# A change to a kernel

A Trainium2 kernel in raw Bass. Each change is traced through the code before it is run; then its result is given, and at the end why.

## The inputs

From the reference program:

~~~python
kernel_name = 'mk_xattn_ffn_d2_seqx_r4_9ff374'
~~~

The reference program's inputs, by name, type and shape:

~~~text
x: float32 [2, 512, 1024]
ctx_4096: float32 [2, 1024, 1024]
mask_BxSxS2_ff0: float32 [2, 512, 1024]
L0_xattn_x1_scale: float32 [1]
L0_xattn_x1_zp: float32 [1]
L0_xattn_x2_scale: float32 [1]
L0_xattn_x2_zp: float32 [1]
L0_ffn_W: float32 [1024, 1024]
L0_ffn_b: float32 [1024]
L0_ffn_A: float32 [8, 16, 1024]
L0_ffn_B: float32 [8, 1024, 16]
L0_ffn_router_W: float32 [8, 1024]
L0_ffn_router_b: float32 [8]
L1_xattn_wq: float32 [1024, 4096]
L1_xattn_wk: float32 [1024, 1024]
L1_xattn_wv: float32 [1024, 1024]
L1_xattn_wo: float32 [4096, 1024]
L1_ffn_W_up: float32 [1024, 1024]
L1_ffn_gate_w: float32 [4, 1024]
L1_ffn_expert_bias: float32 [4]
L1_ffn_lora_A: float32 [4, 8, 1024]
L1_ffn_lora_B: float32 [4, 1024, 8]
~~~

## The kernel

This version passes the check below. Parts that the changes do not touch are left out, as marked.

~~~python
from contextlib import ExitStack
import concourse.bass as bass
from concourse import mybir
F32 = mybir.dt.float32
F32R = mybir.dt.float32r
BF16 = mybir.dt.bfloat16
ALU = mybir.AluOpType
ACT = mybir.ActivationFunctionType
AX = mybir.AxisListType.X
MAGIC = 12582912.0
EPS = 1e-5
LOWEST = -3.4028234663852886e38
SP, PE, DV, AC, PO = "sync", "tensor", "vector", "scalar", "gpsimd"
class Queues:
    def __init__(self, nc, ctx):
        self.nc, self.ctx = nc, ctx
        self.q = {e: [] for e in (SP, PE, DV, AC, PO)}
        self.sems, self.count = {}, {}
    def op(self, eng, fn, w=(), s=None, inc=1):
        for name, value in w:
            self.q[eng].append((name, value, None))
        if s is None:
            self.q[eng].append((None, 0, fn))
            return None
        if s not in self.sems:
            self.sems[s] = self.ctx.enter_context(self.nc.semaphore(s))
            self.count[s] = 0
        self.count[s] += inc
        sem = self.sems[s]
        self.q[eng].append((None, 0, lambda e: fn(e).then_inc(sem, inc)))
        return (s, self.count[s])
    def dma(self, dst, src, w=(), s=None, eng=SP):
        return self.op(eng, lambda e: e.dma_start(dst, src), w, s, 16)
    def emit(self, eng, e):
        seen = {}
        for name, value, fn in self.q[eng]:
            if fn is not None:
                fn(e)
            elif seen.get(name, 0) < value:
                seen[name] = value
                e.wait_ge(self.sems[name], value)
def fl(ap):
    return ap.rearrange("p a b -> p (a b)")
def f32(ap):
    return ap.bitcast(F32)
def build(nc, A, out):
    with ExitStack() as ctx:
        build_in(nc, ctx, A, out)
def build_in(nc, ctx, A, out):
    Q = Queues(nc, ctx)
    op, dma = Q.op, Q.dma
    def alloc(stack, name, shape, dt=F32):
        return stack.enter_context(nc.sbuf_tensor(name, shape, dt))
    ps = ctx.enter_context(nc.psum_tensor("ps", [128, 8, 512], F32))
    k_d = nc.dram_tensor("k_scratch", [16, 128, 2, 1024], F32, kind="Internal").ap()
    v_d = nc.dram_tensor("v_scratch", [16, 128, 2, 1024], F32, kind="Internal").ap()
    h_d = nc.dram_tensor("h_scratch", [2, 128, 8, 2, 512], F32, kind="Internal").ap()
    x2_d = nc.dram_tensor("x2_scratch", [8, 128, 1024], F32, kind="Internal").ap()
    x3_d = nc.dram_tensor("x3_scratch", [8, 128, 1024], F32, kind="Internal").ap()
    def bank(b):
        return ps[:, b, :]
    def pair(b):
        return fl(ps[:, b:b + 2, :])
    def copy_hi(dst, src, w, s):
        return op(AC, lambda e: e.copy(dst, src), w, s)
    def sub_lo(eng, dst, src, hi, w, s):
        return op(eng, lambda e: e.tensor_tensor(dst, src, f32(hi), ALU.subtract), w, s)
    def tt(dst, a, b, o, w, s, eng=DV):
        return op(eng, lambda e: e.tensor_tensor(dst, a, b, o), w, s)
    def tsc(dst, a, s1, s2, o1, o2, w, s):
        if o2 is None:
            return op(DV, lambda e: e.tensor_scalar(dst, a, s1, None, o1), w, s)
        return op(DV, lambda e: e.tensor_scalar(dst, a, s1, s2, o1, o2), w, s)
    def stt(dst, a, sc, b, o1, o2, w, s):
        return op(DV, lambda e: e.scalar_tensor_tensor(out=dst, in0=a, scalar=sc, in1=b, op0=o1, op1=o2), w, s)
    def mm(dst, l, r, start, stop, w=(), s=None):
        return op(PE, lambda e: e.matmul(dst, l, r, start=start, stop=stop), w, s)
    def mm3(dst, lh, ll, rh, rl, start, stop, w=(), s=None):
        mm(dst, ll, rh, start, False, w)
        mm(dst, lh, rl, False, False)
        return mm(dst, lh, rh, False, stop, (), s)
    def transpose(dst, src, ident, w=(), s=None):
        return op(PE, lambda e: e.transpose(dst, src, ident), w, s)
# ... lines 84 to 100 left out
        return tsc(dst, x, c[:, 12:13], c[:, 19:20], ALU.subtract, ALU.mult, [t] + wdst, s)
    def rope(src, cos, sin, u, t, w, wu, s):
        tt(u, src, cos, ALU.mult, w + wu, None)
        tt(t[0:64], src[64:128], sin[64:128], ALU.mult, (), None)
        return tt(t[64:128], src[0:64], sin[0:64], ALU.mult, (), s)
    NR = 3
    one = ExitStack()
    x_lo = alloc(one, "x_lo", [128, 4, 1024])
    raw = alloc(one, "raw", [128, NR, 1024])
    spare = alloc(one, "spare", [128, 2, 1024], F32R)
    x_hi = alloc(one, "x_hi", [128, 4, 1024])
    slots = alloc(one, "slots", [128, 8, 2, 1024], F32R)
    wh = alloc(one, "wh", [128, 2, 1024], F32R)
    wl = alloc(one, "wl", [128, 2, 1024], F32R)
    cosk = alloc(one, "cosk", [128, 1024])
    sink = alloc(one, "sink", [128, 1024])
    u_sb = alloc(one, "u_sb", [128, 2, 512])
    t_sb = alloc(one, "t_sb", [128, 512])
    khl = alloc(one, "khl", [128, 2, 2, 512], F32R)
    ctab = alloc(one, "ctab", [128, 1024])
    tmp = alloc(one, "tmp", [128, 3, 1024])
    ts_sb = alloc(one, "ts_sb", [128, 2, 512], F32R)
    l0 = ExitStack()
    identb = alloc(l0, "identb", [128, 128], BF16)
    onesb = alloc(l0, "onesb", [128, 128], BF16)
    bq = alloc(l0, "bq", [128, 8, 1024], BF16)
    a1T = alloc(l0, "a1T", [128, 8, 512], BF16)
    a_sb = alloc(l0, "a_sb", [128, 2, 1024], BF16)
    l0.close()
    h2 = ExitStack()
    h2h = alloc(h2, "h2h", [128, 8, 512], F32R)
    h2l = alloc(h2, "h2l", [128, 8, 512], F32R)
    h2.close()
    one.close()
    two = ExitStack()
    hTa = alloc(two, "hTa", [128, 4, 2, 512], F32R)
    wqh = alloc(two, "wqh", [128, 3, 512], F32R)
    wql = alloc(two, "wql", [128, 3, 512], F32R)
    araw = alloc(two, "araw", [128, 4, 512])
    hTb = alloc(two, "hTb", [128, 4, 2, 512], F32R)
    ksb = alloc(two, "ksb", [128, 2, 2, 1024], F32R)
    mask = alloc(two, "mask", [128, 4, 1024])
    psb = alloc(two, "psb", [128, 3, 1024])
    qsb = alloc(two, "qsb", [128, 2, 2, 512], F32R)
    pth = alloc(two, "pth", [128, 8, 512], F32R)
    ptl = alloc(two, "ptl", [128, 8, 512], F32R)
    vsb = alloc(two, "vsb", [128, 2, 1024], F32R)
    cosq = alloc(two, "cosq", [128, 512])
    sinq = alloc(two, "sinq", [128, 512])
    osb = alloc(two, "osb", [128, 2, 2, 2, 512], F32R)
    woh = alloc(two, "woh", [128, 2, 2, 512], F32R)
    wol = alloc(two, "wol", [128, 2, 2, 512], F32R)
    ua = alloc(two, "ua", [128, 512])
    ta = alloc(two, "ta", [128, 512])
    rb = alloc(two, "rb", [128, 512])
    xa = alloc(two, "xa", [128, 4, 1024])
    st = alloc(two, "st", [128, 4, 16])
    two.close()
    three = ExitStack()
    upa = alloc(three, "upa", [128, 2, 2, 1024], F32R)
    upb = alloc(three, "upb", [128, 1, 2, 1024], F32R)
    ag_raw = alloc(three, "ag_raw", [128, 288])
    agh = alloc(three, "agh", [128, 8, 36], F32R)
    agl = alloc(three, "agl", [128, 8, 36], F32R)
    alloc(three, "pad0", [128, 160])
    raw3 = alloc(three, "raw3", [128, 2, 1024])
    upc = alloc(three, "upc", [128, 2, 2, 1024], F32R)
    upd = alloc(three, "upd", [128, 1, 2, 1024], F32R)
    h4 = alloc(three, "h4", [128, 2, 1024])
    x3 = alloc(three, "x3", [128, 3, 1024])
    lbr = alloc(three, "lbr", [128, 1024])
    h4h = alloc(three, "h4h", [128, 2, 8, 128], F32R)
    h4l = alloc(three, "h4l", [128, 2, 8, 128], F32R)
    alloc(three, "pad1", [128, 1024])
    upe = alloc(three, "upe", [128, 2, 2, 1024], F32R)
    lbh = alloc(three, "lbh", [128, 1024], F32R)
    lbl = alloc(three, "lbl", [128, 1024], F32R)
    y = alloc(three, "y", [128, 2, 1024])
    zs = alloc(three, "zs", [128, 2, 128])
    zth = alloc(three, "zth", [128, 2, 128], F32R)
    ztl = alloc(three, "ztl", [128, 2, 128], F32R)
    g_sb = alloc(three, "g_sb", [128, 2, 32])
    eb = alloc(three, "eb", [128, 8])
    three.close()
    def x_tile(i):
        return x_lo[:, i, :] if i < 4 else x_hi[:, i - 4, :]
    def slot(i, hl):
        s = i % 9
        if s == 6:
            return spare[:, hl, :]
        return slots[:, s if s < 6 else s - 1, hl, :]
    free = {}
    def fr(key):
        return list(free.get(key, []))
    raws = [(r, []) for r in range(NR)]
    def load_split(src, hi, lo, w, eng=PO):
        r, wr = raws.pop(0)
        d = dma(raw[:, r, :], src, wr, f"d_raw{r}")
        h = copy_hi(hi, raw[:, r, :], [d] + w, "a_hi")
        l = sub_lo(eng, lo, raw[:, r, :], hi, [h] + w, "p_lo" if eng == PO else "v_lo")
        raws.append((r, [l]))
        return [h, l]
    tok_c = {}
    def load_c(i, eng=PO):
        src = A["ctxT"][i // 8, i % 8] if i < 16 else A["W"][i - 16]
        tok_c[i] = load_split(src, slot(i, 0), slot(i, 1), fr(("c", i % 9)), eng)
    units = [(b, g, kind) for b in range(2) for g in range(8) for kind in "kv"]
    tok_w = {}
    def load_w(n, eng=PO):
        if n < 32:
            b, g, kind = units[n]
            src = A["wk" if kind == "k" else "wv"][g]
        else:
            src = A["loraA"] if n == 32 else A["loraB"]
        tok_w[n] = load_split(src, wh[:, n % 2, :], wl[:, n % 2, :], fr(("w", n % 2)), eng)
    load_w(0)
    load_c(0, DV)
    load_w(1)
    for k in range(1, 8):
        load_c(k, DV if k % 2 else PO)
    t_cos = [dma(cosk[:, :], A["cosk"], (), "d_cosk"), dma(sink[:, :], A["sink"], (), "d_sink")]
    t_id = dma(identf[:, :], A["identf"], (), "d_identf")
    t_idb = [dma(identb[:, :], A["identb"], (), "d_identb"), dma(onesb[:, :], A["onesb"], (), "d_onesb")]
    t_sc = dma(scal[:, 0:4], A["scal"], (), "d_scal")
    t_x = {}
    for i in range(8):
        t_x[i] = [dma(x_tile(i), A["x"][i], (), f"d_x{i}")]
    tsc(scal[:, 6:7], scal[:, 1:2], -1.0, 128.0, ALU.mult, ALU.add, [t_sc], None)
    tsc(scal[:, 7:8], scal[:, 3:4], -1.0, 128.0, ALU.mult, ALU.add, (), None)
    op(DV, lambda e: e.reciprocal(scal[:, 4:5], scal[:, 0:1]))
    op(DV, lambda e: e.reciprocal(scal[:, 5:6], scal[:, 2:3]))
    t_s = tt(scal[:, 8:9], scal[:, 0:1], scal[:, 2:3], ALU.mult, (), "v_scal")
    t_s = tsc(scal[:, 9:10], scal[:, 6:7], scal[:, 7:8], 1024.0, ALU.mult, ALU.mult, [t_s], "v_scal")
    kv_n = [0]
    tok_kd, tok_vd = {}, {}
    late = []
    def kv_products(group):
        banks = [(kv_n[0] + j) % 4 for j in range(len(group))]
        last = {}
        for k in range(8):
            for j, (n, half) in enumerate(group):
                b, bk = units[n][0], banks[j]
                c = b * 8 + k
                rh = slot(c, 0)[:, half * 512:half * 512 + 512]
                rl = slot(c, 1)[:, half * 512:half * 512 + 512]
                lh, ll = wh[:, n % 2, k * 128:k * 128 + 128], wl[:, n % 2, k * 128:k * 128 + 128]
                end = n % 16 == 15 and half == 1
                last[j] = mm3(bank(bk), lh, ll, rh, rl, k == 0, k == 7,
                              tok_w[n] + tok_c[c] + (fr(("b", bk)) if k == 0 else []),
                              "t_kv" if k == 7 or end else None)
                if end:
                    free[("c", c % 9)] = [last[j]]
        for j, (n, half) in enumerate(group):
            free[("w", n % 2)] = [last[j]]
        return [(n, half, banks[j], last[j]) for j, (n, half) in enumerate(group)]
    stores = []
    def store(dst, o, w, toks):
        def issue():
            td = dma(dst, f32(khl[:, o, :, :]), w, f"d_khl{o}")
            free[("khl", o)] = [td]
            toks.append(td)
        stores.append(issue)
    def issue_stores():
        while stores:
            stores.pop(0)()
    def kv_store(n, half, bk, t):
        b, g, kind = units[n]
        o = kv_n[0] % 2
        kv_n[0] += 1
        u = u_sb[:, o, :]
        if kind == "k":
            cs = slice(half * 512, half * 512 + 512)
            tr = rope(bank(bk), cosk[:, cs], sink[:, cs], u, t_sb[:, :], [t] + t_cos + fr("t"), fr(("u", o)), "v_kr")
            free[("b", bk)] = [tr]
            tu = tt(u, u, t_sb[:, :], ALU.add, [tr], "p_ku", eng=PO)
            free["t"] = [tu]
            th = copy_hi(khl[:, o, 0, :], u, [tu] + fr(("khl", o)), "a_khi")
            tl = sub_lo(PO, khl[:, o, 1, :], u, khl[:, o, 0, :], [th] + fr(("khl", o)), "p_klo")
            free[("u", o)] = [tl]
            store(k_d[b * 8 + g, :, :, cs], o, [th, tl], tok_kd.setdefault(b * 8 + g, []))
            return
        tu = op(AC, lambda e: e.copy(u, bank(bk)), [t] + fr(("u", o)), "a_vt")
        free[("b", bk)] = [tu]
        def finish():
            for j in range(4):
                t2 = transpose(ps[:, 6, j * 128:j * 128 + 128], u[:, j * 128:j * 128 + 128], identf[:, :],
                               [tu, t_id] + fr(("b", 6)), "t_vtr" if j == 3 else None)
            free[("u", o)] = [t2]
            th = copy_hi(khl[:, o, 0, :], bank(6), [t2] + fr(("khl", o)), "a_khi")
            tl = sub_lo(DV, khl[:, o, 1, :], bank(6), khl[:, o, 0, :], [th] + fr(("khl", o)), "v_klo")
            free[("b", 6)] = [tl]
            store(v_d[b * 8 + g, :, :, half * 512:half * 512 + 512], o, [th, tl], tok_vd.setdefault(b * 8 + g, []))
        late.append(finish)
    temps = [(tmp[:, k, :], []) for k in range(3)]
    def take():
        return temps.pop(0)
    def give(t, toks):
        temps.append((t, toks))
    R = small[:, 0:8]
    def quantise(q, src, rs, z, dst, w, wd, s):
        t = tsc(q, src, scal[:, rs:rs + 1], scal[:, z:z + 1], ALU.mult, ALU.add, w, "v_q")
        t2 = tsc(q, q, MAGIC, MAGIC, ALU.add, ALU.max, [t], "v_q")
        t3 = tsc(dst, q, MAGIC + 255.0, -(MAGIC + 128.0), ALU.min, ALU.add, [t2] + wd, s)
        return t, t3
    tok_a1T, tok_bq = [], {}
    n_a = [0]
    def background_x(b):
        pend = []
        for i in range(4):
            tile = b * 4 + i
            h, wh_ = take()
            th = layernorm(x_tile(tile), h, t_x[tile], wh_, "v_h")
            yield
            while pend:
                pend.pop(0)()
            a = n_a[0] % 2
            n_a[0] += 1
            av = a_sb[:, a, :]
            _, ta_ = quantise(h, h, 4, 1, av, [th, t_s], fr(("a", a)), "v_a")
            give(h, [ta_])
            t = op(AC, lambda e, av=av, tile=tile: e.activation(av, av, ACT.Copy, accum_out=R[:, tile:tile + 1]),
                   [ta_], "a_rs")
            tsc(R[:, tile:tile + 1], R[:, tile:tile + 1], scal[:, 7:8], None, ALU.mult, None, [t], "v_rs")
            def turn(i=i, a=a, t=t):
                pb = bank(7).bitcast(BF16)
                for k8 in range(8):
                    t2 = transpose(pb[:, k8 * 128:k8 * 128 + 128], a_sb[:, a, k8 * 128:k8 * 128 + 128], identb[:, :],
                                   [t] + t_idb + fr(("b", 7)), "t_atr" if k8 == 7 else None)
                free[("a", a)] = [t2]
                t2 = op(AC, lambda e: e.copy(a1T[:, :, i * 128:i * 128 + 128],
                                             pb.rearrange("p (k t) -> p k t", k=8)),
                        [t2] + fr("a1T"), "a_a1T")
                free[("b", 7)] = [t2]
                tok_a1T.append(t2)
            pend.append(turn)
            yield
        while pend:
            pend.pop(0)()
    def background_c(b):
        def load(k):
            r, wr = raws.pop(0)
            return r, dma(raw[:, r, :], A["ctx"][b, k], wr, f"d_raw{r}")
        ahead = load(0)
        yield
        for k in range(8):
            r, d = ahead
            if k < 7:
                ahead = load(k + 1)
            _, tq = quantise(raw[:, r, :], raw[:, r, :], 5, 3, bq[:, k, :], [d, t_s], fr("bq"), "v_bq")
            raws.append((r, [tq]))
            tok_bq[k] = tq
            yield
    def l0_product(b):
        w = list(tok_a1T) + list(tok_bq.values()) + t_idb
        for nh in range(2):
            for k in range(8):
                t = mm(bank(4 + nh), onesb[:, :], bq[:, k, nh * 512:nh * 512 + 512], k == 0, k == 7,
                       w + fr(("b", 4 + nh)), "t_l0" if k == 7 else None)
            t_c = tsc(ctab[:, nh * 512:nh * 512 + 512], bank(4 + nh), scal[:, 6:7], scal[:, 9:10], ALU.mult, ALU.add,
                      [t], "v_ctab")
            free[("b", 4 + nh)] = [t_c]
        for n in range(8):
            i, nh = n // 2, n % 2
            tile, bk = b * 4 + i, 4 + n % 2
            for k in range(8):
                t = mm(bank(bk), a1T[:, k, i * 128:i * 128 + 128], bq[:, k, nh * 512:nh * 512 + 512],
                       k == 0, k == 7, fr(("b", bk)), "t_l0" if k == 7 else None)
            q, wq_ = take()
            xs = x_tile(tile)[:, nh * 512:nh * 512 + 512]
            t2 = stt(q[:, 0:512], bank(bk), R[:, tile:tile + 1], ctab[:, nh * 512:nh * 512 + 512], ALU.add, ALU.add,
                     [t, t_c] + wq_, "v_l0")
            free[("b", bk)] = [t2]
            t3 = stt(xs, q[:, 0:512], scal[:, 8:9], xs, ALU.mult, ALU.add, [t2], "v_l0")
            give(q, [t3])
            t_x[tile] = [t3]
        free["bq"] = free["a1T"] = [t]
        tok_a1T.clear()
        free["ctab"] = [t2]
        return t
    def finish_late():
        while late:
            late.pop(0)()
    def run_kv(ns, bx, bc=iter(())):
        ns = list(ns)
        if ns[0] % 16 == 0:
            groups = [[(ns[0], 0), (ns[0], 1), (ns[1], 0), (ns[1], 1)]]
            ns = ns[2:]
        else:
            groups = []
        groups += [[(n, half)] for n in ns for half in range(2)]
        for group in groups:
            if len(group) == 1 and group[0][1] == 0 and group[0][0] + 1 not in tok_w:
                load_w(group[0][0] + 1)
            issue_stores()
            done = kv_products(group)
            if len(group) > 1:
                load_w(group[-1][0] + 1, DV)
            while late:
                late.pop(0)()
            for u in done:
                if len(done) > 1:
                    finish_late()
                    issue_stores()
                kv_store(*u)
                next(bc if units[u[0]][2] == "k" else bx, None)
        for rest in (bc, bx):
            for _ in rest:
                pass
    run_kv(range(0, 16), background_x(0), background_c(0))
    load_w(17)
    for k in range(8):
        load_c(8 + k)
    finish_late()
    l0_product(0)
    run_kv(range(16, 24), background_x(1), background_c(1))
    finish_late()
    t_l0 = l0_product(1)
    w_h2 = [t_l0]
    t_bias = dma(ctab[:, :], A["bias"], fr("ctab"), "d_bias")
    t_rt = [dma(small[:, 64:128], A["rw"], (), "d_rw"), dma(small[:, 40:56], A["rb"], (), "d_rb")]
    tok_h2, tok_ts = {}, {}
    def ffn_norm(tile):
        h, w = take()
        t = layernorm(x_tile(tile), h, t_x[tile], w, "v_h")
        t_x[tile] = [tt(x_tile(tile), x_tile(tile), ctab[:, :], ALU.add, [t, t_bias], "p_xb", eng=PO)]
        return h, t
    def tile_transposes(h, t):
        for j in range(8):
            t2 = transpose(ps[:, 4 + j // 4, (j % 4) * 128:(j % 4) * 128 + 128], h[:, j * 128:j * 128 + 128],
                           identf[:, :], [t, t_id] + (fr(("b", 4)) + fr(("b", 5)) if j == 0 else []),
                           "t_htr" if j == 7 else None)
        give(h, [t2])
        return t2
    def ffn_transposes(tile, h, t):
        i = tile % 4
        t2 = tile_transposes(h, t)
        dst = h2h[:, :, i * 128:i * 128 + 128]
        src = pair(4).rearrange("p (k t) -> p k t", k=8)
        w = w_h2 + fr(("h2", i))
        th = copy_hi(dst, src, [t2] + w, "a_h2")
        tl = sub_lo(DV, h2l[:, :, i * 128:i * 128 + 128], src, dst, [th] + w, "v_h2")
        free[("b", 4)] = free[("b", 5)] = [tl]
        tok_h2[i] = [th, tl]
    def router(b):
        w = [x for v in tok_h2.values() for x in v]
        op(DV, lambda e: e.tensor_reduce(small[:, 8:16], f32(h2h[:, :, 179:511]), AX, ALU.add), w)
        t = op(DV, lambda e: e.tensor_reduce(small[:, 16:24], f32(h2l[:, :, 179:511]), AX, ALU.add), (), "v_rt")
        t = tt(small[:, 8:16], small[:, 8:16], small[:, 16:24], ALU.add, [t], "v_rt")
        qbc, wq_ = take()
        t_q = op(DV, lambda e: e.tensor_copy(qbc.rearrange("p (k m) -> p k m", k=8),
                                             small[:, 8:16].unsqueeze(2).broadcast_to([128, 8, 128])),
                 [t] + wq_, "v_rt")
        def end():
            for k in range(8):
                t2 = mm(ps[:, 6, 0:8], qbc[:, k * 128:k * 128 + 128], small[:, 64 + k * 8:72 + k * 8], k == 0, k == 7,
# ... lines 456 to 490 left out
    for half in range(2):
        issue_stores()
        done = kv_products([(31, half)])
        finish_late()
        kv_store(*done[0])
    t_kv_end = done[0][3]
    temps.append((cosk[:, :], [("v_kr", Q.count["v_kr"])]))
    for i in range(17, 19):
        load_c(i)
    load_w(33)
    def lora_t(b):
        for k in range(8):
            t = mm3(bank(7), wh[:, 0, k * 128:k * 128 + 128], wl[:, 0, k * 128:k * 128 + 128], h2h[:, k, :],
                    h2l[:, k, :], k == 0, k == 7,
                    tok_w[32] + [x for v in tok_h2.values() for x in v] + (fr(("b", 7)) if k == 0 else []),
                    "t_lt" if k == 7 else None)
        return t
    def lora_scale(b, t):
        u = u_sb[:, 0, :]
        t2 = tsc(u, bank(7), small[:, 37 + b:38 + b], None, ALU.mult, None, [t, tok_r[b]] + fr(("u", 0)), "v_ts")
        free[("b", 7)] = [t2]
        w = fr("ts")
        th = copy_hi(ts_sb[:, 0, :], u, [t2] + w, "a_ts")
        tl = sub_lo(DV, ts_sb[:, 1, :], u, ts_sb[:, 0, :], [th] + w, "v_tl")
        free[("u", 0)] = [tl]
        tok_ts[b] = [th, tl]
    tok_x2, tok_hd = {}, {}
    def ffn_main(i, k, nh, bk):
        return mm3(bank(bk), h2h[:, k, i * 128:i * 128 + 128], h2l[:, k, i * 128:i * 128 + 128],
                   slot(16 + k, 0)[:, nh * 512:nh * 512 + 512], slot(16 + k, 1)[:, nh * 512:nh * 512 + 512],
                   k == 0, False, tok_c[16 + k] + tok_h2[i] + (fr(("b", bk)) if k == 0 else []),
                   "t_fm" if k == 7 else None)
    def ffn_half(i, nh, bk):
        for k in range(8):
            t = ffn_main(i, k, nh, bk)
        if nh:
            free[("h2", i)] = [t]
    def ffn_end(b, i, bks):
        tile = b * 4 + i
        x = x_tile(tile)
        for nh in range(2):
            t = mm3(bank(bks[nh]), ts_sb[:, 0, i * 128:i * 128 + 128], ts_sb[:, 1, i * 128:i * 128 + 128],
                    wh[:, 1, nh * 512:nh * 512 + 512], wl[:, 1, nh * 512:nh * 512 + 512], False, True,
                    tok_w[33] + tok_ts[b], "t_fl")
            xs = x[:, nh * 512:nh * 512 + 512]
            t2 = tt(xs, bank(bks[nh]), xs, ALU.add, [t] + t_x[tile], "v_x2")
            free[("b", bks[nh])] = [t2]
        free["ts"] = [t]
        tok_x2[tile] = dma(x2_d[tile], x, [t2], f"d_x{tile}")
        h, w = take()
        t = layernorm(x, h, [t2], w, "v_h")
        held[("h3", tile)] = (h, t)
        return t
    def h3_out(tile):
        b, i = tile // 4, tile % 4
        t2 = tile_transposes(*held[("h3", tile)])
        for j in range(2):
            th = copy_hi(khl[:, j, 0, :], bank(4 + j), [t2] + fr(("khl", j)), "a_khi")
            tl = sub_lo(DV, khl[:, j, 1, :], bank(4 + j), khl[:, j, 0, :], [th], "v_klo")
            free[("b", 4 + j)] = [tl]
            for hl in range(2):
                td = dma(h_d[b, :, 4 * j:4 * j + 4, hl, i * 128:i * 128 + 128],
                         f32(khl[:, j, hl, :]).rearrange("p (k t) -> p k t", k=4), [tl, th], f"d_khl{j}")
            free[("khl", j)] = [td]
            tok_hd.setdefault(b, []).append(td)
    t = lora_t(0)
    issue_stores()
    finish_late()
    issue_stores()
    lora_scale(0, t)
    for i in range(19, 24):
# ... lines 562 to 591 left out
    lora_scale(1, t_lt)
    edge_x = [tok_x2[i] for i in range(4)] + [t_n3]
    edge_raw = [t for _, w in raws for t in w]
    tok_wq, tok_wo, tok_q, tok_h3 = {}, {}, {}, {}
    n_ar = [0]
    for r in range(4):
        free[("ar", r)] = [t_kv_end]
    for r in range(3):
        free[("wq", r)] = edge_raw
    def load_split2(src, hi, lo, w):
        r = n_ar[0] % 4
        n_ar[0] += 1
        d = dma(araw[:, r, :], src, fr(("ar", r)), f"d_ar{r}")
        h = copy_hi(hi, araw[:, r, :], [d] + w, "a_whi")
        l = sub_lo(PO, lo, araw[:, r, :], hi, [h] + w, "p_wlo")
        free[("ar", r)] = [l]
        return [h, l]
    def load_wq(n):
        if n >= 128:
            return
        head, half = (n // 2) % 32, n % 2
        sl = n % 3
        tok_wq[n] = load_split2(A["wq"][head, :, half * 512:half * 512 + 512], wqh[:, sl, :], wql[:, sl, :],
                                fr(("wq", sl)))
    def hT(k, hl):
        return hTa[:, k, hl, :] if k < 4 else hTb[:, k - 4, hl, :]
    def load_h(b, w, wt):
        dst = hTa[:, 2 * w:2 * w + 2, :, :] if w < 2 else hTb[:, 2 * w - 4:2 * w - 2, :, :]
        tok_h3[(b, w)] = dma(f32(dst), h_d[b, :, 2 * w:2 * w + 2, :, :], tok_hd[b] + wt, f"d_h{w}")
    ffn_end(1, 0, [0, 1])
    load_h(0, 0, edge_x)
    load_wq(0)
    ffn_half(1, 1, 3)
    h3_out(4)
    ffn_end(1, 1, [2, 3])
    load_h(0, 1, edge_x)
    load_wq(1)
    ffn_half(2, 0, 0)
    h3_out(5)
    ffn_half(2, 1, 1)
    ffn_end(1, 2, [0, 1])
    load_wq(2)
    ffn_half(3, 0, 2)
    h3_out(6)
    ffn_half(3, 1, 3)
    ffn_end(1, 3, [2, 3])
    edge = [("t_fl", Q.count["t_fl"]), ("v_klo", Q.count["v_klo"]), ("v_h2", Q.count["v_h2"]),
            ("v_tl", Q.count["v_tl"]), ("v_h", Q.count["v_h"]), ("p_klo", Q.count["p_klo"]),
            ("p_xb", Q.count["p_xb"]), ("a_khi", Q.count["a_khi"])]
    edge += [tok_x2[i] for i in range(8)]
    def load_wo(q):
        j, nh = (q - 2) // 2, q % 2
        if q < 2 or j >= 32:
            return
        tok_wo[q] = []
        for i in range(2):
            head = (2 * j + i) % 32
            tok_wo[q] += load_split2(A["wo"][head, :, nh * 512:nh * 512 + 512], woh[:, nh, i, :], wol[:, nh, i, :],
                                     fr(("wo", nh)))
    tok_k, tok_v, tok_m, tok_xa = {}, {}, {}, {}
    def load_k(G):
        if G < 16:
            tok_k[G] = dma(f32(ksb[:, G % 2, :, :]), k_d[G], tok_kd[G] + fr(("k", G % 2)), f"d_k{G % 2}")
    def load_v(G):
        if G < 16:
            tok_v[G] = dma(f32(vsb[:, :, :]), v_d[G], tok_vd[G] + fr("v"), "d_v")
    def load_mask(b, i, w):
        tok_m[(b, i)] = dma(mask[:, i, :], A["mask"][b * 4 + i], w, f"d_m{i}")
    def q_part(H, k, bk=5):
        for k in (k, k + 1):
            n = 2 * H + k // 4
            sl = n % 3
            c = (k % 4) * 128
            t = mm3(bank(bk), wqh[:, sl, c:c + 128], wql[:, sl, c:c + 128], hT(k, 0), hT(k, 1),
                    k == 0, k == 7, tok_wq[n] + [tok_h3[(H // 32, k // 2)]] + (fr(("b", bk)) if k == 0 else []),
                    "t_q" if k % 2 else None)
        if k % 4 == 3:
            free[("wq", (2 * H + k // 4) % 3)] = [t]
        if H == 31:
            load_h(1, k // 2, [t])
        return t
    def q_end(H, t, bk=5):
        o = H % 2
        tr = rope(bank(bk), cosq[:, :], sinq[:, :], ua[:, :], ta[:, :], [t] + t_cq + fr("ta"), fr("ua"), "v_qr")
        free[("b", bk)] = [tr]
        tu = tt(ua[:, :], ua[:, :], ta[:, :], ALU.add, [tr], "p_qu", eng=PO)
        free["ta"] = [tu]
        w = fr(("q", o))
        th = copy_hi(qsb[:, o, 0, :], ua[:, :], [tu] + w, "a_qhi")
        tl = sub_lo(PO, qsb[:, o, 1, :], ua[:, :], qsb[:, o, 0, :], [th] + w, "p_qlo")
        free["ua"] = [tl]
        tok_q[H] = [th, tl]
    n_p = [0]
    tok_p, tok_pt = {}, {}
    def scores(H, i):
        b, G, o = H // 32, H // 4, H % 2
        for nh in range(2):
            t = mm3(bank(nh), qsb[:, o, 0, i * 128:i * 128 + 128], qsb[:, o, 1, i * 128:i * 128 + 128],
                    ksb[:, G % 2, 0, nh * 512:nh * 512 + 512], ksb[:, G % 2, 1, nh * 512:nh * 512 + 512], True, True,
                    tok_q[H] + [tok_k[G]] + fr("s_bank"), "t_s" if nh else None)
        if i == 3:
            free[("q", o)] = [t]
            if H % 4 == 3:
                free[("k", G % 2)] = [t]
        r = n_p[0] % 3
        n_p[0] += 1
        P = psb[:, r, :]
        c = st[:, H % 4, :]
        tm = op(DV, lambda e: e.tensor_tensor_reduce(out=P, in0=pair(0), in1=mask[:, i, :], scale=1.0,
                                                     scalar=LOWEST, op0=ALU.add, op1=ALU.max,
                                                     accum_out=c[:, i:i + 1]),
                [t, tok_m[(b, i)]] + fr(("p", r)), "v_max")
        free["s_bank"] = [tm]
        if H == 31:
            load_mask(1, i, [tm])
        tn = tsc(c[:, 4 + i:5 + i], c[:, i:i + 1], -1.0, None, ALU.mult, None, [tm], "v_nmax")
        te = op(AC, lambda e: e.activation(P, P, ACT.Exp, bias=c[:, 4 + i:5 + i], accum_out=c[:, 8 + i:9 + i]),
                [tn, tm], "a_exp")
        tok_p[(H, i)] = (r, te)
    turn_banks = [2, 3, 7]
    n_tb = [0]
    def next_turn_bank():
        bk = turn_banks[n_tb[0] % 3]
        n_tb[0] += 1
        return bk
    def p_turn(H, i, half):
        r, te = tok_p[(H, i)]
        bk = next_turn_bank()
        for k in range(4):
            c = (half * 4 + k) * 128
            t = transpose(ps[:, bk, k * 128:k * 128 + 128], psb[:, r, c:c + 128],
                          identf[:, :], [te] + fr(("tb", bk)), "t_p" if k == 3 else None)
        free[("p", r)] = [t]
        src = bank(bk).rearrange("p (k t) -> p k t", k=4)
        ks, qs = slice(half * 4, half * 4 + 4), slice(i * 128, i * 128 + 128)
        w = fr("pt")
        th = copy_hi(pth[:, ks, qs], src, [t] + w, "a_pt")
        tl = sub_lo(DV, ptl[:, ks, qs], src, pth[:, ks, qs], [th] + w, "v_pt")
        free[("tb", bk)] = [tl]
        tok_pt.setdefault(H, []).extend([th, tl])
    tok_rb, tok_ri = {}, {}
    def inverse(H):
        c = st[:, H % 4, :]
        tok_ri[H] = op(DV, lambda e: e.reciprocal(c[:, 12:16], c[:, 8:12]), [tok_p[(H, 3)][1]], "v_rinv")
    def inverse_rows(H):
        c = st[:, H % 4, :]
        bk = next_turn_bank()
        for i in range(4):
            t2 = transpose(ps[:, bk, i * 128:i * 128 + 128], c[:, 12 + i:13 + i].broadcast_to([128, 128]),
                           identf[:, :], [tok_ri[H]] + fr(("tb", bk)), "t_rb" if i == 3 else None)
        t3 = op(AC, lambda e: e.copy(rb[:, :], bank(bk)), [t2] + fr("rb"), "a_rb")
        free[("tb", bk)] = [t3]
        tok_rb[H] = t3
    def values(H):
        w = tok_pt[H] + [tok_v[H // 4]] + fr("o_bank")
        for k in range(8):
            t = mm3(bank(4), vsb[:, 0, k * 128:k * 128 + 128], vsb[:, 1, k * 128:k * 128 + 128],
                    pth[:, k, :], ptl[:, k, :], k == 0, k == 7, w, "t_av" if k == 7 else None)
        free["pt"] = [t]
        if H % 4 == 3:
            free["v"] = [t]
        return t
    tok_o = {}
    def o_out(H, t):
        t2 = tt(ta[:, :], bank(4), rb[:, :], ALU.mult, [t, tok_rb[H]] + fr("ta"), "v_o")
        free["o_bank"] = free["rb"] = [t2]
        j, i = (H // 2) % 2, H % 2
        w = fr(("o", j))
        th = copy_hi(osb[:, j, i, 0, :], ta[:, :], [t2] + w, "a_o")
        tl = sub_lo(DV, osb[:, j, i, 1, :], ta[:, :], osb[:, j, i, 0, :], [th] + w, "v_olo")
        free["ta"] = [tl]
        tok_o[H] = [th, tl]
    tok_x3 = {}
    def wo_part(q, i):
        j, nh = (q - 2) // 2, q % 2
        if q < 2 or j >= 32:
            return
        b = j // 16
        for hd in range(2):
            t = mm3(bank(6), osb[:, j % 2, hd, 0, i * 128:i * 128 + 128], osb[:, j % 2, hd, 1, i * 128:i * 128 + 128],
                    woh[:, nh, hd, :], wol[:, nh, hd, :], hd == 0, hd == 1,
                    tok_wo[q] + tok_o[2 * j] + tok_o[2 * j + 1] + (fr(("b", 6)) if hd == 0 else []),
                    "t_wo" if hd else None)
        if i == 3:
            free[("wo", nh)] = [t]
            if nh:
                free[("o", j % 2)] = [t]
        xs = xa[:, i, nh * 512:nh * 512 + 512]
        t = tt(xs, bank(6), xs, ALU.add, [t, tok_xa[(b, i)]], "v_xa")
        free[("b", 6)] = [t]
        if j % 16 == 15 and nh:
            tok_x3[b * 4 + i] = dma(x3_d[b * 4 + i], xa[:, i, :], [t], f"d_xs{i}")
            if b == 0:
                tok_xa[(1, i)] = dma(xa[:, i, :], x2_d[4 + i], [tok_x3[i], tok_x2[4 + i]], f"d_xa{i}")
    q_part(0, 0, 7)
    q_part(0, 2, 7)
    q_part(1, 0, 6)
    q_part(1, 2, 6)
    h3_out(7)
    edge += [("t_htr", Q.count["t_htr"]), ("v_klo", Q.count["v_klo"]), ("d_khl0", Q.count["d_khl0"]),
             ("d_khl1", Q.count["d_khl1"])]
    for key in [("k", 0), ("k", 1), "v", ("p", 0), ("p", 1), ("p", 2), "pt", ("q", 0), ("q", 1), ("o", 0), ("o", 1),
                ("wo", 0), ("wo", 1), "ua", "ta", "rb"]:
        free[key] = edge
    free[("tb", 2)], free[("tb", 3)] = fr(("b", 2)), fr(("b", 3))
    free["s_bank"] = fr(("b", 0)) + fr(("b", 1))
    free["o_bank"] = fr(("b", 4))
    load_h(0, 2, edge)
    load_wq(3)
    t_cq = [dma(cosq[:, :], A["cosq"], edge, "d_cosq"), dma(sinq[:, :], A["sinq"], edge, "d_sinq")]
    load_h(0, 3, edge)
    load_k(0)
    load_mask(0, 0, edge)
    load_mask(0, 1, edge)
    load_v(0)
    for i in range(2, 4):
        load_mask(0, i, edge)
    for i in range(4):
        tok_xa[(0, i)] = dma(xa[:, i, :], x2_d[i], [tok_x2[i]] + edge, f"d_xa{i}")
    q_part(0, 4, 7)
    q_end(0, q_part(0, 6, 7), 7)
    q_part(1, 4, 6)
    t = q_part(1, 6, 6)
    load_wq(4)
    load_wq(5)
    q_end(1, t, 6)
    free[("tb", 7)] = fr(("b", 7))
    scores(0, 0)
    scores(0, 1)
    n3 = [0]
    tok_up, t_x3, tok_ag = {}, {}, []
    pend3 = {}
    def up(k, hl):
        t, j = [(upa, 0), (upa, 1), (upb, 0), (upc, 0), (upc, 1), (upd, 0), (upe, 0), (upe, 1)][k]
        return t[:, j, hl, :]
    def load_up(k, w):
        r = n3[0] % 2
        n3[0] += 1
        d = dma(raw3[:, r, :], A["up"][k], fr(("ar", 2 * r)) + fr(("ar", 2 * r + 1)), f"d_r3{r}")
        h = copy_hi(up(k, 0), raw3[:, r, :], [d] + w, "a_up")
        l = sub_lo(PO, up(k, 1), raw3[:, r, :], up(k, 0), [h] + w, "p_up")
        free[("ar", 2 * r)] = free[("ar", 2 * r + 1)] = [l]
        tok_up[k] = [h, l]
    def load_x3(i, w=()):
        sl = i % 3
        t_x3[i] = dma(x3[:, sl, :], x3_d[i], [tok_x3[i]] + list(w) + fr(("x3", sl)), f"d_x3{sl}")
    tok_h4, tok_z, tok_zt, tok_n = {}, {}, {}, {}
    def norm3(i):
        tok_n[i] = layernorm(x3[:, i % 3, :], h4[:, i % 2, :], [t_x3[i]], fr(("h4", i % 2)), "v_h4")
    def trans3(i):
        sl = i % 2
        for j in range(8):
            t2 = transpose(ps[:, 2 + j // 4, (j % 4) * 128:(j % 4) * 128 + 128], h4[:, sl, j * 128:j * 128 + 128],
                           identf[:, :], [tok_n[i]] + fr(("tb", 2)) + fr(("tb", 3)), "t_h4" if j == 7 else None)
        free[("h4", sl)] = [t2]
        src = pair(2).rearrange("p (k t) -> p k t", k=8)
        w = fr(("h4t", sl))
        th = copy_hi(h4h[:, sl, :, :], src, [t2] + w, "a_h4")
        tl = sub_lo(DV, h4l[:, sl, :, :], src, h4h[:, sl, :, :], [th] + w, "v_h4l")
        free[("tb", 2)] = free[("tb", 3)] = [tl]
        tok_h4[i] = [th, tl]
    def gate(i):
        sl = i % 2
        for k in range(8):
            t = mm3(ps[:, 7, 0:36], h4h[:, sl, k, :], h4l[:, sl, k, :], agh[:, k, :], agl[:, k, :], k == 0, k == 7,
                    tok_h4[i] + tok_ag + fr(("tb", 7)), "t_g" if k == 7 else None)
        g = g_sb[:, sl, :]
        t = tt(g[:, 0:4], ps[:, 7, 32:36], eb[:, 0:4], ALU.add, [t, t_eb] + fr(("g", sl)), "v_g")
        t = op(DV, lambda e: e.reduce_max(g[:, 4:5], g[:, 0:4], AX), [t], "v_g")
        t = tsc(g[:, 8:12], g[:, 0:4], g[:, 4:5], None, ALU.is_equal, None, [t], "v_g")
        t = op(DV, lambda e: e.tensor_tensor_scan(g[:, 12:16], eb[:, 4:8], g[:, 8:12], 0.0, ALU.mult, ALU.add),
               [t], "v_g")
        t = stt(g[:, 16:20], g[:, 12:16], 1.0, g[:, 8:12], ALU.is_equal, ALU.mult, [t], "v_g")
        t = tt(zs[:, sl, 0:32].rearrange("p (e r) -> p e r", e=4), ps[:, 7, 0:32].rearrange("p (e r) -> p e r", e=4),
               g[:, 16:20].unsqueeze(2).broadcast_to([128, 4, 8]), ALU.mult, [t, t_zz] + fr(("zs", sl)), "v_z")
        free[("tb", 7)] = [t]
        free[("g", sl)] = [t]
        tok_z[i] = t
    def before_three(p):
        nonlocal t_eb, t_zz, t_lbz, t_lb
        if p == 62:
            w = [("t_q", Q.count["t_q"])]
            for k in range(4):
                load_up(k, w)
            d = dma(ag_raw[:, :], A["ag"], w, "d_ag")
            agf, agf2 = agh[:, :, :].rearrange("p a b -> p (a b)"), agl[:, :, :].rearrange("p a b -> p (a b)")
            th = copy_hi(agf, ag_raw[:, :], [d], "a_ag")
            tok_ag.extend([th, sub_lo(PO, agf2, ag_raw[:, :], agf, [th], "p_ag")])
        if p == 63:
            load_up(4, [("t_q", Q.count["t_q"])])
            load_up(5, fr(("k", 0)))
            w = [("v_max", Q.count["v_max"])]
            for i in range(3):
                load_x3(i, w)
            d0 = op(DV, lambda e: e.memset(lbr[:, :], 0.0), w, "v_lbz")
            t_lb = dma(lbr[0:32, :], A["lb"], [d0], "d_lb")
            for sl in range(2):
                free[("h4", sl)] = fr(("k", 1))
                free[("h4t", sl)] = [("t_p", Q.count["t_p"]), ("t_s", Q.count["t_s"])]
        if p == 64:
            w = fr("pt")
            load_up(6, w)
            load_up(7, w)
            th = copy_hi(lbh[:, :], lbr[:, :], [t_lb] + w, "a_lb")
            tok_lb.extend([th, sub_lo(PO, lbl[:, :], lbr[:, :], lbh[:, :], [th], "p_lb")])
            t_eb = dma(eb[:, :], A["eb"], w, "d_eb")
            t_zz = op(DV, lambda e: e.memset(zs[:, :, :], 0.0), w, "v_zz")
            for sl in range(2):
                free[("y", sl)] = free[("zt", sl)] = free[("g", sl)] = free[("zs", sl)] = w
            norm3(0)
            norm3(1)
    t_eb = t_zz = t_lbz = t_lb = None
    tok_lb = []
    for p in range(66):
        if p % 4 == 0:
            load_k(p // 4 + 1)
        if 1 <= p and p + 2 < 64:
            load_wq(2 * (p + 2) + 2) if p > 0 else None
        elif p == 0:
            load_wq(6)
        load_wo(p + 1)
        if 1 <= p <= 64:
            o_out(p - 1, values(p - 1))
            if (p - 1) % 4 == 3:
                load_v((p - 1) // 4 + 1)
        for w in range(4):
            if w == 3 and p < 64:
                inverse(p)
            if p < 64:
                p_turn(p, w, 0)
            if p < 64:
                if p + 2 < 64:
                    tq = q_part(p + 2, 2 * w)
                p_turn(p, w, 1)
                if w == 1 and p + 2 < 64:
                    load_wq(2 * (p + 2) + 3)
            if p == 65 and w in (0, 2):
                trans3(w // 2)
            if p == 65 and w in (1, 3):
                gate(w // 2)
            wo_part(p, w)
            if w == 3 and p < 64:
                inverse_rows(p)
            if w < 2:
                if p < 64:
                    scores(p, w + 2)
            elif p + 1 < 64:
                scores(p + 1, w - 2)
        if p + 2 < 64:
            q_end(p + 2, tq)
        before_three(p)
    for bk in (0, 1, 4, 5):
        free[("b", bk)] = fr("s_bank") + fr("o_bank") + fr(("b", 5))
    def z_turn(i):
        sl = i % 2
        t = transpose(ps[:, 6, 0:128], zs[:, sl, :], identf[:, :], [tok_z[i]] + fr(("b", 6)), "t_z")
        free[("zs", sl)] = [t]
        w = fr(("zt", sl))
        th = copy_hi(zth[:, sl, :], ps[:, 6, 0:128], [t] + w, "a_z")
        tl = sub_lo(DV, ztl[:, sl, :], ps[:, 6, 0:128], zth[:, sl, :], [th] + w, "v_zl")
        free[("b", 6)] = [tl]
        tok_zt[i] = [th, tl]
    def main3(i, k, nh, bk):
        sl = i % 2
        mm3(bank(bk), h4h[:, sl, k, :], h4l[:, sl, k, :], up(k, 0)[:, nh * 512:nh * 512 + 512],
            up(k, 1)[:, nh * 512:nh * 512 + 512], k == 0, False,
            tok_up[k] + tok_h4[i] + (fr(("b", bk)) if k == 0 else []))
    tok_out = []
    def end3(i, bks):
        sl = i % 2
        for nh in range(2):
            t = mm3(bank(bks[nh]), zth[:, sl, :], ztl[:, sl, :], lbh[:, nh * 512:nh * 512 + 512],
                    lbl[:, nh * 512:nh * 512 + 512], False, True, tok_zt[i] + tok_lb, "t_l3")
            t2 = tt(y[:, sl, nh * 512:nh * 512 + 512], bank(bks[nh]), x3[:, i % 3, nh * 512:nh * 512 + 512], ALU.add,
                    [t, t_x3[i]] + fr(("y", sl)), "v_y")
            free[("b", bks[nh])] = [t2]
            tok_out.append(dma(out[i, :, nh * 512:nh * 512 + 512], y[:, sl, nh * 512:nh * 512 + 512], [t2],
                               f"d_y{sl}{nh}"))
        free[("h4t", sl)] = free[("zt", sl)] = [t]
        free[("x3", i % 3)] = [t2]
        free[("y", sl)] = tok_out[-2:]
    for i in range(8):
        bks = [[0, 1], [4, 5]][i % 2]
        if 1 <= i < 7:
            norm3(i + 1)
        for k in range(8):
            main3(i, k, 0, bks[0])
        if 1 <= i < 7:
            trans3(i + 1)
# ... lines 981 to 991 left out
    def _(e):
        Q.emit(SP, e)
    @block.tensor
    def _(e):
        Q.emit(PE, e)
    @block.vector
    def _(e):
        Q.emit(DV, e)
    @block.scalar
    def _(e):
        Q.emit(AC, e)
    @block.gpsimd
    def _(e):
        Q.emit(PO, e)
def kernel(**inp):
# ... lines 1007 to 1010 left out
    def c(a):
        return np.ascontiguousarray(a)
    f = {k: np.asarray(v) for k, v in inp.items()}
    ctx = f["ctx_4096"]
    def slices(w, n):
        return c(w.reshape(8, 128, n, 128).transpose(2, 1, 0, 3).reshape(n, 128, 1024))
    def rows(w, m):
        return c(w.reshape(8, 128, m).transpose(1, 0, 2).reshape(128, 8 * m))
# ... lines 1019 to 1024 left out
    sink = np.concatenate([sin, -sin], 0).astype(np.float32)
    cosq = (np.concatenate([cos, cos], 0)[:, :512] / root).astype(np.float32)
    sinq = (np.concatenate([sin, -sin], 0)[:, :512] / root).astype(np.float32)
    scal = np.concatenate([f[n].reshape(1) for n in
                           ("L0_xattn_x1_scale", "L0_xattn_x1_zp", "L0_xattn_x2_scale", "L0_xattn_x2_zp")])
    onehot = np.zeros((128, 8), np.float32)
    onehot[np.arange(128), np.arange(128) // 16] = 1
    rb = np.concatenate([np.tile(f["L0_ffn_router_b"][None, :], (128, 1)), onehot], 1)
    eb = np.concatenate([np.tile(f["L1_ffn_expert_bias"][None, :], (128, 1)), np.ones((128, 4), np.float32)], 1)
    arrays = {
# ... lines 1035 to 1041 left out
        "scal": np.tile(scal[None, :], (128, 1)),
        "cosk": cosk, "sink": sink, "cosq": cosq, "sinq": sinq,
        "wk": slices(f["L1_xattn_wk"], 8), "wv": slices(f["L1_xattn_wv"], 8), "wq": slices(f["L1_xattn_wq"], 32),
        "wo": f["L1_xattn_wo"].reshape(32, 128, 1024),
        "W": f["L0_ffn_W"].T.reshape(8, 128, 1024),
        "bias": np.tile(f["L0_ffn_b"][None, :], (128, 1)),
        "loraA": rows(f["L0_ffn_A"].reshape(128, 1024).T, 128),
        "loraB": f["L0_ffn_B"].transpose(0, 2, 1).reshape(128, 1024),
        "rw": rows(f["L0_ffn_router_W"].T, 8),
        "rb": rb, "eb": eb,
        "up": f["L1_ffn_W_up"].T.reshape(8, 128, 1024),
        "ag": rows(np.concatenate([f["L1_ffn_lora_A"].reshape(32, 1024).T, f["L1_ffn_gate_w"].T], 1), 36),
# ... lines 1054 to 1057 left out
    aps = {k[3:]: nc.dram_tensor(k, v.shape, mybir.dt.from_np(v.dtype), kind="ExternalInput").ap()
           for k, v in arrays.items()}
    o = nc.dram_tensor("out_0", (8, 128, 1024), F32, kind="ExternalOutput").ap()
# ... lines 1061 to 1064 left out
~~~

## The check

Each version is built for the chip and then run in the instruction-level simulator with its race detector on. The run must end, and the outputs must be finite and agree with the reference within bounds. A version can fail by a data race, a semaphore race, a deadlock, NaN or inf, wrong values, a read of memory that it has not written, or a refusal by the build. The simulator fills memory that was never written with NaN and refuses most reads of bytes that still belong to an earlier tile.

## Change 1, to the kernel above

~~~diff
--- before.py
+++ after.py
@@ -140,13 +140,13 @@
     hTb = alloc(two, "hTb", [128, 4, 2, 512], F32R)
     ksb = alloc(two, "ksb", [128, 2, 2, 1024], F32R)
     mask = alloc(two, "mask", [128, 4, 1024])
+    cosq = alloc(two, "cosq", [128, 512])
+    sinq = alloc(two, "sinq", [128, 512])
     psb = alloc(two, "psb", [128, 3, 1024])
     qsb = alloc(two, "qsb", [128, 2, 2, 512], F32R)
     pth = alloc(two, "pth", [128, 8, 512], F32R)
     ptl = alloc(two, "ptl", [128, 8, 512], F32R)
     vsb = alloc(two, "vsb", [128, 2, 1024], F32R)
-    cosq = alloc(two, "cosq", [128, 512])
-    sinq = alloc(two, "sinq", [128, 512])
     osb = alloc(two, "osb", [128, 2, 2, 2, 512], F32R)
     woh = alloc(two, "woh", [128, 2, 2, 512], F32R)
     wol = alloc(two, "wol", [128, 2, 2, 512], F32R)
@@ -171,7 +171,7 @@
     lbr = alloc(three, "lbr", [128, 1024])
     h4h = alloc(three, "h4h", [128, 2, 8, 128], F32R)
     h4l = alloc(three, "h4l", [128, 2, 8, 128], F32R)
-    alloc(three, "pad1", [128, 1024])
+    alloc(three, "pad1", [128, 2048])
     upe = alloc(three, "upe", [128, 2, 2, 1024], F32R)
     lbh = alloc(three, "lbh", [128, 1024], F32R)
     lbl = alloc(three, "lbl", [128, 1024], F32R)
@@ -399,7 +399,6 @@
                 late.pop(0)()
             for u in done:
                 if len(done) > 1:
-                    finish_late()
                     issue_stores()
                 kv_store(*u)
                 next(bc if units[u[0]][2] == "k" else bx, None)
@@ -407,10 +406,10 @@
             for _ in rest:
                 pass
     run_kv(range(0, 16), background_x(0), background_c(0))
+    finish_late()
     load_w(17)
     for k in range(8):
         load_c(8 + k)
-    finish_late()
     l0_product(0)
     run_kv(range(16, 24), background_x(1), background_c(1))
     finish_late()
@@ -635,10 +634,8 @@
     h3_out(6)
     ffn_half(3, 1, 3)
     ffn_end(1, 3, [2, 3])
-    edge = [("t_fl", Q.count["t_fl"]), ("v_klo", Q.count["v_klo"]), ("v_h2", Q.count["v_h2"]),
-            ("v_tl", Q.count["v_tl"]), ("v_h", Q.count["v_h"]), ("p_klo", Q.count["p_klo"]),
-            ("p_xb", Q.count["p_xb"]), ("a_khi", Q.count["a_khi"])]
-    edge += [tok_x2[i] for i in range(8)]
+    edge_w = [("t_fl", Q.count["t_fl"])]
+    edge_h = [("v_h", Q.count["v_h"]), ("p_xb", Q.count["p_xb"])] + [tok_x2[i] for i in range(4, 8)]
     def load_wo(q):
         j, nh = (q - 2) // 2, q % 2
         if q < 2 or j >= 32:
@@ -783,29 +780,32 @@
             tok_x3[b * 4 + i] = dma(x3_d[b * 4 + i], xa[:, i, :], [t], f"d_xs{i}")
             if b == 0:
                 tok_xa[(1, i)] = dma(xa[:, i, :], x2_d[4 + i], [tok_x3[i], tok_x2[4 + i]], f"d_xa{i}")
+    free[("k", 0)] = free[("k", 1)] = edge_w
+    load_k(0)
+    load_mask(0, 0, edge_w)
+    load_h(0, 2, edge_h)
+    load_h(0, 3, edge_h)
+    t_cq = [dma(cosq[:, :], A["cosq"], edge_w, "d_cosq"), dma(sinq[:, :], A["sinq"], edge_w, "d_sinq")]
     q_part(0, 0, 7)
     q_part(0, 2, 7)
+    load_mask(0, 1, edge_w)
     q_part(1, 0, 6)
     q_part(1, 2, 6)
     h3_out(7)
-    edge += [("t_htr", Q.count["t_htr"]), ("v_klo", Q.count["v_klo"]), ("d_khl0", Q.count["d_khl0"]),
-             ("d_khl1", Q.count["d_khl1"])]
-    for key in [("k", 0), ("k", 1), "v", ("p", 0), ("p", 1), ("p", 2), "pt", ("q", 0), ("q", 1), ("o", 0), ("o", 1),
-                ("wo", 0), ("wo", 1), "ua", "ta", "rb"]:
+    edge = edge_w + edge_h + [("v_klo", Q.count["v_klo"]), ("v_h2", Q.count["v_h2"]), ("v_tl", Q.count["v_tl"]),
+                              ("p_klo", Q.count["p_klo"]), ("t_htr", Q.count["t_htr"]),
+                              ("d_khl0", Q.count["d_khl0"]), ("d_khl1", Q.count["d_khl1"])]
+    for key in [("p", 0), ("p", 1), ("p", 2), ("q", 0), ("q", 1)]:
+        free[key] = edge_w
+    for key in ["v", "pt", ("o", 0), ("o", 1), ("wo", 0), ("wo", 1), "ua", "ta", "rb"]:
         free[key] = edge
     free[("tb", 2)], free[("tb", 3)] = fr(("b", 2)), fr(("b", 3))
     free["s_bank"] = fr(("b", 0)) + fr(("b", 1))
     free["o_bank"] = fr(("b", 4))
-    load_h(0, 2, edge)
     load_wq(3)
-    t_cq = [dma(cosq[:, :], A["cosq"], edge, "d_cosq"), dma(sinq[:, :], A["sinq"], edge, "d_sinq")]
-    load_h(0, 3, edge)
-    load_k(0)
-    load_mask(0, 0, edge)
-    load_mask(0, 1, edge)
+    for i in range(2, 4):
+        load_mask(0, i, edge_w)
     load_v(0)
-    for i in range(2, 4):
-        load_mask(0, i, edge)
     for i in range(4):
         tok_xa[(0, i)] = dma(xa[:, i, :], x2_d[i], [tok_x2[i]] + edge, f"d_xa{i}")
     q_part(0, 4, 7)
@@ -887,7 +887,7 @@
             t_lb = dma(lbr[0:32, :], A["lb"], [d0], "d_lb")
             for sl in range(2):
                 free[("h4", sl)] = fr(("k", 1))
-                free[("h4t", sl)] = [("t_p", Q.count["t_p"]), ("t_s", Q.count["t_s"])]
+                free[("h4t", sl)] = [("t_p", Q.count["t_p"]), ("v_qr", Q.count["v_qr"])]
         if p == 64:
             w = fr("pt")
             load_up(6, w)
@@ -919,22 +919,28 @@
                 inverse(p)
             if p < 64:
                 p_turn(p, w, 0)
+                if w == 3:
+                    p_turn(p, w, 1)
             if p < 64:
                 if p + 2 < 64:
                     tq = q_part(p + 2, 2 * w)
-                p_turn(p, w, 1)
+                if w < 3:
+                    p_turn(p, w, 1)
                 if w == 1 and p + 2 < 64:
                     load_wq(2 * (p + 2) + 3)
             if p == 65 and w in (0, 2):
                 trans3(w // 2)
             if p == 65 and w in (1, 3):
                 gate(w // 2)
-            wo_part(p, w)
+            if w:
+                wo_part(p, w)
             if w == 3 and p < 64:
                 inverse_rows(p)
             if w < 2:
                 if p < 64:
                     scores(p, w + 2)
+                if w == 0:
+                    wo_part(p, w)
             elif p + 1 < 64:
                 scores(p + 1, w - 2)
         if p + 2 < 64:
~~~

### Trace

1. The diff, hunk by hunk.
 - `cosq` and `sinq` move from after `vsb` to after `mask`, so `psb`, `qsb`, `pth`, `ptl` and `vsb` each move up 1024 words.
 - `pad1` grows from 1024 to 2048 words, which moves `upe`, `lbh`, `lbl`, `y`, `zs` and the tiles after them.
 - `run_kv` loses `finish_late()` inside `for u in done`. This touches `late`, `stores`, `khl`, `u_sb` and bank 6.
 - The `finish_late()` after the first `run_kv` moves ahead of `load_w(17)`.
 - `edge` is split into `edge_w` (`t_fl`) and `edge_h` (`v_h`, `p_xb`, four x2 stores).
 - `load_k(0)`, two mask loads, `load_h(0, 2)`, `load_h(0, 3)` and the cosq and sinq loads move ahead of `q_part(0, 0, 7)`; free keys `k`, `p` and `q` take `edge_w`.
 - `free[("h4t", sl)]` waits `v_qr` in place of `t_s`.
 - In the main loop, `p_turn(p, 3, 1)` comes earlier and `wo_part(p, 0)` comes after `scores(p, 2)`.

2. Layout, in words from the start of the region. Stage one: `x_hi` 9216–13312, `slots` 13312–29696, `wh` to 31744, `wl` to 33792, `cosk` and `sink` to 35840, `u_sb` to 36864, `t_sb` to 37376, `khl` to 39424. Stage two: `hTb` 9216–13312, `ksb` to 17408, `mask` to 21504, `cosq` to 22016, `sinq` to 22528, `psb` to 25600, `qsb` to 27648, `pth` to 31744, `ptl` to 35840, `vsb` to 37888, then `osb`. The two moved tables add nothing to the total, so `osb` and what follows keep their places.

3. Do the buffers that wait only on `edge_w` lie where `t_fl` is the last use? `ksb`, `mask`, `cosq`, `sinq`, `psb` and `qsb` end at 27648, inside `slots`. The matmuls read those bytes, and the tensor engine waited for the split writers through `tok_c`. The last `t_fl` comes after every such matmul, which complete in program order on that engine. The `edge_w` buffers are ordered.

4. Does `edge_h` cover `hTb`, which lies over `x_hi`? The stores `tok_x2[4]` to `tok_x2[7]`, the `p_xb` update and the last `v_h` layernorm read are all in it, and it is taken after `ffn_end(1, 3, ...)`. The layernorm body is left out, but its final operation is the `v_h` one. `a_khi` is gone from `edge`, yet every `a_khi` writer is waited on by a `v_klo` or `p_klo` operation that stays in the list. This closes.

5. Can the earlier loads stall the SP queue for ever? They wait on `t_fl`, `v_h`, `p_xb`, d_x stores and `tok_hd[0]`, whose DMAs are all queued earlier. `h3_out(7)` issues its stores afterwards, and no waited count depends on them. No cycle is present.

6. Stage three: `h4h` is 21504–23552, over `cosq`, `sinq` and `psb` slot 0. `h4l` is 23552–25600, over `psb` slots 1 and 2. `pad1` covers `qsb`, and `upe` starts at 27648, on `pth`. The bytes of `h4h` and `h4l` need the last rope (`v_qr`, final at p = 61) and the last score transpose (`t_p`, final at p = 63). `qsb` is under the pad, so `t_s` is no longer needed. `zs` and its neighbours lie on `vsb`, read last by `t_av`, which `fr("pt")` holds. This closes.

7. Loop reorder: `p_turn(p, 3, 1)` now precedes the `q_part` of w = 3, and turn banks still rotate 2, 3, 7 with `fr(("tb", bk))`. `wo_part(p, 0)` uses bank 6 with `fr(("b", 6))` and is still before `wo_part(p, 1)`. Tokens are taken at their definitions, so the order closes.

8. Now the removed `finish_late()`. First group of `run_kv(range(0, 16), ...)`: `[(0,0),(0,1),(1,0),(1,1)]`, where unit 0 is k and unit 1 is v. `o = kv_n[0] % 2` gives 0, 1, 0, 1.
 - (0,0): k writes `khl` slot 0 and queues a store.
 - (0,1): `issue_stores()` issues that one; k writes slot 1 and queues a store.
 - (1,0): `issue_stores()` issues slot 1. The v branch copies to `u_sb` slot 0 and appends `finish` to `late`.
 - (1,1): `issue_stores()` finds nothing; `u_sb` slot 1 is filled and a second `finish` is appended.
 With the old line, the first `finish` ran before (1,1) and its store was issued there. Now both wait in `late`.

9. Next group, `[(2,0)]`: `issue_stores()` finds nothing, and the products run. Then `while late: late.pop(0)()` runs both finishes. The first writes `khl` slot 0 through `copy_hi` and `sub_lo` and queues a store; the second does the same for slot 1. Bank 6 is ordered between them by `free[("b", 6)]`.

10. Does anything issue those stores before slot 0 is written again? In the loop over `done`, `if len(done) > 1:` is false for one entry, so `issue_stores()` is not called. `kv_store(2, 0, ...)` has `kv_n[0]` = 4, so o = 0 again, and unit 2 is k. It runs `th = copy_hi(khl[:, o, 0, :], u, [tu] + fr(("khl", o)), "a_khi")`.

11. What is `fr(("khl", 0))` at that moment? It is set only inside `issue`, by `free[("khl", o)] = [td]`. The last issued store of slot 0 is that of (0,0), so the token is d_khl0 = 16. The pending v store has no token yet; it is emitted at the start of group (2,1), waiting only for its own `th` and `tl`.

12. So ScalarE and then GpSimd overwrite `khl` slot 0 with k data, while the SP DMA reads slot 0 for `v_d[0]`, half 0. The new copy waits `tu`, which reaches back through `v_kr` and `t_kv` but to no completion of that DMA. The DMA waits for earlier increments only and does not precede the copy. No semaphore orders read and overwrite in either direction. Slot 1 escapes: its next writer, (2,1), comes after `issue_stores()` has set its token.

13. The same sequence recurs in `run_kv(range(16, 24), ...)`, as 16 % 16 is 0. The moved `finish_late()` before `load_w(17)` handles the single finish of (15,1) and harms nothing.

14. Weighing: the relaid memory, the early loads and the reorder all close. The `khl` slot 0 overwrite is present in the program on every schedule and comes early, in the first pass over keys and values. Mixed values in `v_d` could follow, but the unordered pair of accesses is met before any output exists. The forecast is a data race between the `v_d` store and the `a_khi`/`p_klo` writes of unit 2.

Verdict before the run: it fails with a data race (chance of passing: 3 in 100).

### Result

The version failed with a data race.

~~~text
RaceCondition: Single-core race (core 0)
WRITE(khl) without proper synchronization with prior op READ(khl) that updates d_khl0 to 32, but this WRITE only waited on d_khl0 >= 16. The prior op is SDMA packets on HWDGE queue of SP (qSPDynamicHW) engines 0,1,2,3,4,5,6,7,8,9,10,11,12,13,14,15 (#31 on engine 0).
Prior Instruction I-101 :  SP DMACopy wait:S[v_klo]>=1 out=[dt.float32@v_scratch_set:[[1024, 256], [1, 1], [1, 512]]] in=[dt.float32@khl_set:[[2048, 128], [512, 2], [1, 512]]] queue=qSPDynamicHW mode=Copy oob_is_err=True cce_op=AluOpType.bypass single_packet=False ant_dge_precooked=False  update:S[d_khl0]+=16
Current Instruction I-21382 : ACT TensorCopy wait:S[p_ku]>=3 out=[dt.float32r@khl_set:[[2048, 128], [1, 512]]] in=[dt.float32@u_sb_set:[[1024, 128], [1, 512]]]  update:S[a_khi]++1
~~~

## Trying a fix

Steps 10 to 12 found it: I-101 is the `v_scratch` store, which brings `d_khl0` to 32; I-21382 is the `a_khi` copy after `p_ku` at 3, unit 2's first half, holding only 16. Issuing pending stores before every `kv_store` supplies that token.

~~~diff
--- before.py
+++ after.py
@@ -399,6 +399,5 @@
                 late.pop(0)()
             for u in done:
-                if len(done) > 1:
-                    issue_stores()
+                issue_stores()
                 kv_store(*u)
                 next(bc if units[u[0]][2] == "k" else bx, None)
~~~

Both postponed v stores are issued after their finishes and before `kv_store(2, 0, ...)`, so `fr(("khl", 0))` holds `d_khl0` at 32; the group at unit 16 is mended alike. The finishes stay postponed. Single groups now queue their v store earlier on SP, but it waits only on work already queued, so no cycle arises. A second fault in the relaid stages remains possible, though the printed waits recount cleanly. Chance of passing: 88 in 100.

The patched version passed the check.

The run confirms that issuing the pending stores in `run_kv` clears the race with nothing new behind it; the patched version was not run on a chip. The patch cures the fault and keeps the finishes postponed. It changes the SP queue order in single groups, where a v store can now precede a weight or context load that it followed before. "before every `kv_store`" is too wide: the printed loop over unit 31 is unpatched, and its slots alternate safely.

## Why change 1 failed

The deciding rule comes from the code and the message: an engine may rewrite a buffer only when the write is ordered after the read of the DMA that reads it; for a DMA on the SP queue, as here, by a wait for that DMA's full semaphore count or for something ordered after its completion. In the earlier kernel the first `finish` ran before (1,1), and the `issue_stores()` next to it issued the store and set the token.

A chip could be harmed: nothing in the code orders the read and the overwrite, and the Trainium skill's DMA page makes the completion semaphore the ordering that an author has.

The trace in hindsight. Steps 8 to 12 decided it, and the result bears out the race that they find. Two details are false, without effect on the verdict. Step 1 puts two mask loads ahead of `q_part(0, 0, 7)`, but only `load_mask(0, 0, edge_w)` is there; `load_mask(0, 1, edge_w)` follows `q_part(0, 2, 7)`. Step 11 says that the `khl` token is set only inside `issue`, but `h3_out` sets it too, with `free[("khl", j)] = [td]`; it is called only after the first pass over keys and values, so the token of 16 stands. Step 5 is incomplete: its list of waits leaves out that `load_k(0)` also waits for `tok_kd[G]`; those stores are queued earlier, so its finding stands. Step 4 rests partly on the left-out body of `layernorm`. Step 13's recurrence at unit 16 follows from the code but is not named by the message. The patched version keeps the moved tables, early loads and loop reorder, so its pass settles those doubts for the simulator, not for a chip. The trace named no second fault, and the run of the patched version showed none.

To carry over. When a change moves a deferred action that both fills a buffer slot and queues its store, check that the store is issued, and its token recorded, before the next writer of that slot looks the token up.
